# A change to a kernel

A Trainium2 kernel in raw Bass. Each change is traced through the code before it is run; then its result is given, and at the end why.

## The inputs

From the reference program:

~~~python
kernel_name = 'mk_macaron_d4_jaxref_r8_d0d5e8'
~~~

The reference program's inputs, by name, type and shape:

~~~text
L0_attn_src: float32 [16, 256, 128]
L0_attn_Wq: float32 [128, 128]
L0_attn_bq: float32 [128]
L0_attn_Wk: float32 [128, 128]
L0_attn_bk: float32 [128]
L0_attn_Wv: float32 [128, 128]
L0_attn_bv: float32 [128]
L0_attn_Wo: float32 [128, 128]
L0_attn_bo: float32 [128]
L0_ffn_wg: float32 [64, 128]
L0_ffn_shared_w1: float32 [768, 128]
L0_ffn_shared_w2: float32 [128, 384]
L0_ffn_expert_w1: float32 [64, 768, 128]
L0_ffn_expert_w2: float32 [64, 128, 384]
L1_attn_in_W: float32 [128, 128]
L1_attn_in_b: float32 [128]
L1_attn_log_dt: float32 [128]
L1_attn_C: float32 [128, 32, 2]
L1_attn_log_A_real: float32 [128, 32]
L1_attn_A_imag: float32 [128, 32]
L1_attn_D_skip: float32 [128]
L1_attn_glu_W: float32 [256, 128]
L1_attn_glu_b: float32 [256]
L1_attn_out_W: float32 [128, 128]
L1_attn_out_b: float32 [128]
L1_ffn_U1: float32 [128, 32]
L1_ffn_V1: float32 [32, 512]
L1_ffn_b1: float32 [512]
L1_ffn_U2: float32 [512, 32]
L1_ffn_V2: float32 [32, 128]
L1_ffn_b2: float32 [128]
L2_attn_Wq: float32 [128, 128]
L2_attn_Wk: float32 [128, 128]
L2_attn_Wv: float32 [128, 128]
L2_attn_Wo: float32 [128, 128]
L2_attn_global_token_indices: int32 [16]
L2_ffn_W1: float32 [512, 128]
L2_ffn_b1: float32 [512]
L2_ffn_W2: float32 [128, 512]
L2_ffn_b2: float32 [128]
L3_attn_ln_w: float32 [128]
L3_attn_ln_b: float32 [128]
L3_attn_in_proj_w: float32 [512, 128]
L3_attn_conv_w: float32 [256, 1, 4]
L3_attn_conv_b: float32 [256]
L3_attn_x_proj_w: float32 [40, 256]
L3_attn_dt_proj_w: float32 [256, 8]
L3_attn_dt_proj_b: float32 [256]
L3_attn_A_log: float32 [256, 16]
L3_attn_D: float32 [256]
L3_attn_out_proj_w: float32 [128, 256]
L3_ffn_qw: float32 [128, 128]
L3_ffn_qb: float32 [128]
L3_ffn_kw: float32 [128, 32]
L3_ffn_kb: float32 [32]
L3_ffn_vw: float32 [128, 32]
L3_ffn_vb: float32 [32]
L3_ffn_ow: float32 [128, 128]
L3_ffn_ob: float32 [128]
L3_ffn_gate_w: float32 [128, 8]
L3_ffn_w1: float32 [8, 128, 256]
L3_ffn_w2: float32 [8, 256, 128]
L3_ffn_norm1_w: float32 [128]
L3_ffn_norm2_w: float32 [128]
~~~

## The kernel

This version passes the check below. Parts that the changes do not touch are left out, as marked.

~~~python
from contextlib import ExitStack
import concourse.bass as bass
from concourse import mybir
F32 = mybir.dt.float32
BF16 = mybir.dt.bfloat16
U32 = mybir.dt.uint32
I32 = mybir.dt.int32
ALU = mybir.AluOpType
ACT = mybir.ActivationFunctionType
AX_X = mybir.AxisListType.X
P = 128
D = 128
TOKENS = 4096
SEQ = 256
TILES = TOKENS // P
TPG = 4
GROUPS = TILES // TPG
GT = TPG * P
# ... lines 19 to 25 left out
class Phase:
# ... lines 27 to 34 left out
    def sb(self, name, shape, dt=F32):
        return self.ctx.enter_context(self.nc.sbuf_tensor(f"{self.name}_{name}", shape, dt))
    def bank(self, name, dt=F32):
        return self.ctx.enter_context(self.nc.psum_tensor(f"{self.name}_{name}", [P, 512], dt))
    def sem(self, name):
        self.sems.append(self.nc.alloc_semaphore(f"{self.name}_{name}"))
        return self.sems[-1]
# ... lines 42 to 56 left out
def stream(eng, n, unroll, step):
    def steps(i, last):
        for u in range(unroll):
            def at(d, u=u):
                if u + d < unroll:
                    return i, u + d, unroll * i + u + d
                return None if last else (i + 1, u + d - unroll, unroll * i + u + d)
            step(at)
    steps(0, False)
    if n // unroll > 2:
        with eng.Fori(1, n // unroll - 1) as i:
            steps(i, False)
    steps(n // unroll - 1, True)
# ... lines 70 to 75 left out
def tiles4(x, g):
    return x[:, bass.ds(TPG * g, TPG), :]
# ... lines 78 to 80 left out
def first(k):
    return isinstance(k, int) and k == 0
class Rsqrt:
# ... lines 84 to 88 left out
    def dve(self, v, src, k, scale, eps):
        nc = self.nc
        nc.vector.tensor_scalar(self.v[:, :], src, scale, eps, ALU.mult, ALU.add).then_inc(self.seeding, 1)
        v.wait_ge(self.seeding, 2 * k + 1)
        nc.vector.tensor_scalar(self.t[:, :].bitcast(I32), self.v[:, :].bitcast(I32), 1, None,
                                ALU.logical_shift_right).then_inc(self.seeding, 1)
        v.wait_ge(self.seeding, 2 * k + 2)
        nc.vector.tensor_scalar(self.y[:, :].bitcast(I32), self.t[:, :].bitcast(I32), -1.0, float(0x5F3759DF),
                                ALU.mult, ALU.add).then_inc(self.seeded, 1)
# ... lines 98 to 121 left out
class Front:
    def __init__(self, ph, c, x, rows=None, perm=None, norm=True, scale=None, bias=None, bank=None, at_once=False):
# ... lines 124 to 130 left out
        self.xnT = [ph.sb(f"xnT{i}", [P, GT]) for i in range(2)]
# ... lines 132 to 139 left out
        self.rows_ready = ph.sem("rows_ready")
        self.turned = ph.sem("turned")
        self.xnT_ready = ph.sem("xnT_ready")
    def dve(self, v, k, p, free=None):
        if self.norm:
            if not self.at_once:
                self.dve_stats(v, k)
            self.dve_rows(v, k, p, free)
            return
        if not first(k):
            hold(v, self.c.mark_v, self.turned, k)
        if free:
            free()
        self.nc.vector.tensor_copy(self.xn[p][:, :, 0:D], tiles4(self.x, k)).then_inc(self.rows_ready, TPG)
    def dve_stats(self, v, k):
        nc = self.nc
        n = self.n
        for t in range(n):
            nc.vector.bn_stats(self.st[:, t:t + 1, :], self.x[:, bass.ds(n * k + t, 1), :]).then_inc(self.stats, 1)
        hold(v, self.c.mark_v, self.stats, n * (k + 1))
        for t in range(n):
            nc.vector.bn_aggr(self.mv[:, t, :], self.st[:, t, :]).then_inc(self.moments, 1)
        v.wait_ge(self.moments, n * (k + 1))
        self.rsqrt.dve(v, self.mv[:, :, 1], k, 1.0, LN_EPS)
    def dve_rows(self, v, k, p, free=None):
# ... lines 165 to 173 left out
        for t in range(TPG):
            s = bass.ds(TPG * k + t, 1) if self.at_once else slice(t, t + 1)
            nc.vector.tensor_scalar(self.xn[p][:, t:t + 1, 0:D], self.x[:, bass.ds(TPG * k + t, 1), :],
                                    self.mv[:, s, 0:1].rearrange("p t o -> p (t o)"), self.rs[:, s], ALU.subtract,
                                    ALU.mult).then_inc(self.rows_ready, 1)
# ... lines 179 to 184 left out
    def pool(self, g, k):
        if self.norm and not self.at_once:
            self.rsqrt.pool(g, k)
    def pe(self, pe, k, p):
        pe.wait_ge(self.rows_ready, TPG * (k + 1))
        if not first(k):
            pe.wait_ge(self.xnT_ready, k)
        for t in range(TPG):
            m = self.nc.tensor.transpose(self.bank[:, t * P:(t + 1) * P], self.xn[p][:, t, 0:D], self.perm[:, :])
        m.then_inc(self.turned, 1)
    def act(self, a, k, p):
        a.wait_ge(self.turned, k + 1)
        if self.scale is None:
            self.nc.scalar.activation(self.xnT[p][:, :], self.bank[:, :], ACT.Copy).then_inc(self.xnT_ready, 1)
        else:
            self.nc.scalar.activation(self.xnT[p][:, :], self.bank[:, :], ACT.Identity, bias=self.bias,
                                      scale=self.scale).then_inc(self.xnT_ready, 1)
class Consts:
    pass
def setup(nc, c, w):
    with Phase(nc, "setup") as ph:
# ... lines 206 to 226 left out
            nc.gpsimd.affine_select(out=c.below[:, :], in_=c.below[:, :], compare_op=ALU.is_gt, fill=0.0, base=0,
                                    pattern=[[1, P]], channel_multiplier=-1).then_inc(made, 1)
            nc.gpsimd.iota(ti[:, :], pattern=[[P, TILES]], base=0, channel_multiplier=1).then_inc(made, 1)
            nc.gpsimd.iota(ei[:, :], pattern=[[1, 64]], base=0, channel_multiplier=0).then_inc(made, 1)
            nc.gpsimd.iota(di[:, :], pattern=[[SUB, DUMPS]], base=TOKENS, channel_multiplier=1).then_inc(made, 1)
        @block.vector
        def _(v):
            nc.vector.memset(c.blank[:, :, :], 0.0).then_inc(blank_made, 1)
            v.wait_ge(made, 11)
            v.wait_ge(blank_made, 1)
            nc.vector.tensor_copy(c.token_id[:, :], ti[:, :]).then_inc(out, 1)
            nc.vector.tensor_copy(c.expert_id[:, :], ei[:, :]).then_inc(out, 1)
            nc.vector.tensor_copy(c.blank[:, :, -1:], di[:, :].unsqueeze(2)).then_inc(blank_made, 1)
            nc.vector.tensor_copy(c.below_b[:, :], c.below[:, :]).then_inc(out, 1)
            nc.vector.tensor_copy(c.ones_b[:, :], c.ones[:, :]).then_inc(out, 1)
def add_output(nc, c, v, ob, o_done, o_free, k):
    v.wait_ge(o_done, k + 1)
# ... lines 244 to 391 stand in the diff
            def step(ins):
                ins.then_inc(tern, 1)
            for j, m in enumerate(mats):
                step(nc.vector.tensor_reduce(part[:, j:j + 1], m, AX_X, ALU.add, apply_absolute_value=True))
            v.wait_ge(sums, 1)
            step(nc.vector.tensor_scalar(scale[:, :], ob[:, 0:2], 1.0 / (512 * D), 1e-8, ALU.mult, ALU.max))
            v.wait_ge(tern, 3)
            step(nc.vector.reciprocal(part[:, :], scale[:, :]))
            n = 4
            for j, m in enumerate(mats):
                v.wait_ge(tern, n)
                step(nc.vector.tensor_scalar(tmp[:, :], m, part[:, j:j + 1], 1.0, ALU.mult, ALU.min))
                v.wait_ge(tern, n + 1)
                step(nc.vector.tensor_scalar(tmp[:, :], tmp[:, :], -1.0, MAGIC, ALU.max, ALU.add))
                v.wait_ge(tern, n + 2)
                step(nc.vector.scalar_tensor_tensor(out=tmp[:, :], in0=tmp[:, :], scalar=-MAGIC, in1=m, op0=ALU.add,
                                                    op1=ALU.subtract))
# ... lines 409 to 423 stand in the diff
                for f in fs:
                    a.wait_ge(h_done, 4 * k + f + 1)
                    nc.scalar.activation(hT[p][:, f, :], hb[f][:, :], ACT.Gelu,
                                         bias=b1[:, f:f + 1]).then_inc(gelu_done, 1)
            def group(at):
                if at(1):
                    gelu(at(1)[2], at(1)[1], (0, 1))
                if at(2):
                    fr.act(a, at(2)[2], at(2)[1])
                if at(1):
                    gelu(at(1)[2], at(1)[1], (2, 3))
            a.wait_ge(weights, 64)
            fr.act(a, 0, 0)
            fr.act(a, 1, 1)
            gelu(0, 0, range(4))
            stream(a, GROUPS, 2, group)
        @block.tensor
        def _(pe):
            pe.wait_ge(tern, 2)
            nc.tensor.matmul(ob[:, 0:2], c.ones[:, :], part[:, :], start=True, stop=True).then_inc(sums, 1)
            pe.wait_ge(tern, 12)
            def hidden(k, p, fs):
                pe.wait_ge(fr.xnT_ready, k + 1)
                for f in fs:
                    if not first(k):
                        pe.wait_ge(gelu_done, 4 * k - 3 + f)
                    nc.tensor.matmul(hb[f][:, :], w1[:, f * P:(f + 1) * P], fr.xnT[p][:, :], start=True,
                                     stop=True).then_inc(h_done, 1)
            def output(k, p, ts):
                if 0 in ts:
                    pe.wait_ge(gelu_done, 4 * k + 4)
                    if not first(k):
# ... lines 456 to 464 stand in the diff
            def group(at):
                i, u, k = at(0)
                if at(1):
                    hidden(at(1)[2], at(1)[1], (0, 1))
                output(k, u, (0, 1))
                if at(2):
                    fr.pe(pe, at(2)[2], at(2)[1])
                if at(1):
                    hidden(at(1)[2], at(1)[1], (2, 3))
                output(k, u, (2, 3))
            fr.pe(pe, 0, 0)
            fr.pe(pe, 1, 1)
            hidden(0, 0, range(4))
            stream(pe, GROUPS, 2, group)
class FullAttention:
    NB, SUBS, LEAD, NX = 16, 8, 14, 7
    DK = 8
    def __init__(self, ph, c, wq, wk, wv, wo, bq=None, bk=None, bv=None, bo=None, addend=None, kept=None):
        def ring(name, n, shape, dt=F32):
            return [ph.sb(f"{name}{i}", shape, dt) for i in range(n)]
        self.nc, self.c, self.ph = ph.nc, c, ph
# ... lines 486 to 492 left out
        self.xn, self.xnT = ring("xn", 2, [P, 2, D]), ph.sb("xnT", [P, T])
# ... lines 494 to 499 left out
        self.pT = ring("pT", self.NP, [P, 512])
# ... lines 501 to 505 left out
        self.acc, self.pb = ph.bank("acc"), ph.bank("misc")
# ... lines 507 to 520 left out
    def real(self, b):
        return 0 <= b < self.NB
# ... lines 523 to 553 left out
    def dve_hide(self, v, f):
# ... lines 555 to 557 left out
        self.nc.vector.tensor_tensor(self.pT[f % self.NP][:, :].rearrange("p (h s) -> p h s", h=2),
                                     self.eb[f % 3][:, :].rearrange("p (h s) -> p h s", h=2),
                                     self.addend[:, f // 8 % 2, :].unsqueeze(1).to_broadcast([P, 2, 2 * P]),
                                     ALU.add).then_inc(self.hidden, 1)
# ... lines 562 to 593 left out
    def dve_stats(self, v, part):
        nc = self.nc
        a, b = ((0, 2), (2, TILES))[part]
        for t in range(a, b):
            nc.vector.bn_stats(self.st[:, t, :], self.c.x[:, t, :]).then_inc(self.stats, 1)
        v.wait_ge(self.stats, b)
        for t in range(a, b):
            nc.vector.bn_aggr(self.mv[:, t, :], self.st[:, t, :]).then_inc(self.moments, 1)
        v.wait_ge(self.moments, b)
        self.ln[part].dve(v, self.mv[:, a:b, 1], 0, 1.0, LN_EPS)
# ... lines 604 to 609 left out
    def dve_rows(self, v, n):
# ... lines 611 to 641 left out
    def dve_values(self, v, n):
# ... lines 643 to 648 left out
        src = self.pb[:, 0:2 * P].rearrange("p (a q i d) -> p a q i d", q=2, i=4, d=8)
# ... lines 650 to 703 left out
    def act_rows(self, a, n):
# ... lines 705 to 707 left out
        self.nc.scalar.activation(self.xnT[:, :], self.pb[:, 0:2 * P], ACT.Copy).then_inc(self.xnT_ready, 1)
    def act_queries_keys(self, a, n):
# ... lines 710 to 714 left out
        qT, kT = self.qkT[n % 2][:, 0, :], self.qkT[n % 2][:, 1, :]
        if self.bk is None:
            nc.scalar.activation(qT, q, ACT.Copy, scale=s).then_inc(self.qkT_ready, 1)
            nc.scalar.activation(kT, k, ACT.Copy).then_inc(self.qkT_ready, 1)
        else:
            nc.scalar.activation(qT, q, ACT.Identity, bias=self.bq[:, 0:1], scale=s).then_inc(self.qkT_ready, 1)
# ... lines 721 to 727 left out
    def act_late_probs(self, a, f):
        a.wait_ge(self.hidden, self.by_vector(f + 1))
        t = self.pT[f % self.NP][:, :]
        self.nc.scalar.activation(t, t, ACT.Exp).then_inc(self.p_late, 1)
    def act_probs(self, a, f):
# ... lines 733 to 735 left out
        self.nc.scalar.activation(self.pT[f % self.NP][:, :], self.eb[f % 3][:, :], ACT.Exp).then_inc(self.p_ready, 1)
    def act_sums(self, a, n):
# ... lines 738 to 740 left out
        self.nc.scalar.activation(self.oU[:, :], self.acc[:, :], ACT.Copy).then_inc(self.acc_read, 1)
    def act_back(self, a, n):
# ... lines 743 to 745 left out
        self.nc.scalar.activation(self.oT[:, :], self.pb[:, 0:2 * P], ACT.Copy).then_inc(self.oT_ready, 1)
# ... lines 747 to 838 left out
    def pe_probs(self, pe, e, q, k):
# ... lines 840 to 843 left out
        if q == 0 and f >= 3:
            if self.on_vector(f - 3):
                pe.wait_ge(self.hidden, self.by_vector(f - 2))
# ... lines 847 to 854 left out
    def pe_weigh(self, pe, e):
# ... lines 856 to 866 left out
        for q in range(2):
            for i in (2, 3, 0, 1):
                f = 2 * e + (i - 2 if i >= 2 else i + 2)
                m = self.nc.tensor.matmul(self.acc[32 * i:32 * i + 32, 2 * P * jj:2 * P * jj + 2 * P],
# ... lines 871 to 873 left out
                                          tile_position=(0, 32 * i), skip_group_check=True)
# ... lines 875 to 901 left out
class BlockAttention:
    NB, DK, B = 16, 16, 64
# ... lines 904 to 912 left out
        self.xn, self.xnT = ring("xn", 2, [P, 2, D]), ph.sb("xnT", [P, T])
# ... lines 914 to 918 left out
        self.pT = ring("pT", 2, [P, 4, T])
# ... lines 920 to 923 left out
        self.fb, self.pb = ph.bank("front"), ph.bank("back")
# ... lines 925 to 936 left out
    def real(self, b):
        return 0 <= b < self.NB
# ... lines 939 to 955 left out
    def pool(self, g):
        self.ln[0].pool(g, 0)
        self.pool_setup(g)
        self.ln[1].pool(g, 0)
        for n in range(self.NB):
            self.pool_residual(g, n)
# ... lines 962 to 980 left out
    def dve_stats(self, v, part):
        nc = self.nc
        a, b = ((0, 2), (2, TILES))[part]
        for t in range(a, b):
            nc.vector.bn_stats(self.st[:, t, :], self.c.x[:, t, :]).then_inc(self.stats, 1)
        v.wait_ge(self.stats, b)
        for t in range(a, b):
            nc.vector.bn_aggr(self.mv[:, t, :], self.st[:, t, :]).then_inc(self.moments, 1)
        v.wait_ge(self.moments, b)
        self.ln[part].dve(v, self.mv[:, a:b, 1], 0, 1.0, LN_EPS)
    def dve_rows(self, v, n):
        part = min(n, 1)
        v.wait_ge(self.ln[part].solved, 1)
        if n >= 2:
            v.wait_ge(self.turned, n - 1)
        for t in range(2):
            at = 2 * n + t - 2 * part
            self.nc.vector.tensor_scalar(self.xn[n % 2][:, t, :], self.c.x[:, 2 * n + t, :],
                                         self.mv[:, 2 * n + t, 0:1], self.ln[part].y[:, at:at + 1], ALU.subtract,
                                         ALU.mult).then_inc(self.rows, 1)
# ... lines 1001 to 1113 left out
    def pe_strips(self, n, which):
        B = self.B
        for a in range(4):
            t, s = a // 2, a % 2
            for i in range(4):
                qk = self.qk[n % self.RING][32 * i:32 * i + 32, s, :, :]
                for k in range(2):
                    tok = slice(t * P + k * B, t * P + k * B + B)
                    m = self.nc.tensor.matmul(self.strip[i][B * k:B * k + B, a * B:a * B + B], qk[:, which, tok],
                                              qk[:, 1 - which, tok], start=True, stop=True,
                                              tile_position=(32 * i, B * k), skip_group_check=True)
# ... lines 1125 to 1174 left out
    def pe_weigh(self, pe, n):
        B = self.B
# ... lines 1177 to 1223 left out
        at = BlockAttention(ph, c, wq, wk, wv, wo, bqs, bk, bv[:, :, :].rearrange("p t d -> p (t d)"), bo)
        weights, ready = ph.sem("weights"), ph.sem("ready")
# ... lines 1226 to 1253 left out
def window_attention(nc, c, name, w):
    with Phase(nc, name) as ph:
# ... lines 1256 to 1263 left out
        at = FullAttention(ph, c, wq, wk, wv, wo, addend=addend, kept=kept)
        weights, placed, step = ph.sem("weights"), ph.sem("placed"), ph.sem("step")
# ... lines 1266 to 1319 left out
        self.R = D + E + 1
# ... lines 1321 to 1339 left out
class Shared:
    F = 3
    def __init__(self, ph, c, w1, w2):
        self.nc, self.c, self.w1, self.w2 = ph.nc, c, w1, w2
        self.hb = [[ph.bank(f"h{j}{i}") for i in range(2)] for j in range(2)]
        self.ob = ph.bank("o")
        self.sT, self.gT = ph.sb("sT", [P, 2, GT]), ph.sb("gT", [P, self.F, GT])
        self.h_done, self.silu_ready, self.gT_ready, self.o_done, self.o_free = (
            ph.sem(s) for s in ("h_done", "silu_ready", "gT_ready", "o_done", "o_free"))
# ... lines 1349 to 1355 left out
    def pe(self, pe, k, xT):
        for f in range(self.F):
            self.pe_hidden(pe, k, xT, f)
        pe.wait_ge(self.gT_ready, self.F * (k + 1) + 2)
        pe.wait_ge(self.o_free, k + 1)
        for t in range(TPG):
            for f in range(self.F):
                m = self.nc.tensor.matmul(self.ob[:, t * D:(t + 1) * D], self.gT[:, f, t * P:(t + 1) * P],
                                          self.w2[:, f, :], start=(f == 0), stop=(f == self.F - 1))
        m.then_inc(self.o_done, 1)
    def act(self, a, k):
        for f in range(self.F):
            n = self.F * k + f
            a.wait_ge(self.h_done, n + 1)
            a.wait_ge(self.gT_ready, n + 1)
            self.nc.scalar.activation(self.sT[:, n_par(k, f), :], self.hb[1][f % 2][:, :],
                                      ACT.Silu).then_inc(self.silu_ready, 1)
# ... lines 1373 to 1386 left out
def route(nc, c, name, w, source, m, gate, E, K, CAP, kind, shared=None):
    with Phase(nc, name) as ph:
        R = D + E + 1
# ... lines 1390 to 1403 left out
        fr = Front(ph, c, source, norm=(kind == "softmax"), at_once=True)
        lb, rb = ph.bank("logits"), ph.bank("rank")
        (weights, consts, row_ready, l_done, l_ready, e_ready, steps, masked, ranked, cum_ready, sent_ready) = (
            ph.sem(s) for s in ("weights", "consts", "row_ready", "l_done", "l_ready", "e_ready", "steps", "masked",
                                "ranked", "cum_ready", "sent_ready"))
# ... lines 1409 to 1577 left out
def experts(nc, c, name, w, rows, tables, w1d, w2d, E, C1, KC, A, gated, sub=SUB, U=4):
    with Phase(nc, name) as ph:
        R = D + E + 1
# ... lines 1581 to 1583 left out
        w1 = [ph.sb(f"w1_{i}", [P, C1 * P]) for i in range(U)]
        w2 = [ph.sb(f"w2_{i}", [P, KC, D]) for i in range(U)]
# ... lines 1586 to 1592 left out
        hb = [[ph.bank(f"h{i}{j}") for j in range(2)] for i in range(2)]
        ob = [ph.bank(f"o{i}") for i in range(2)]
        loaded = [ph.sem(f"loaded{i}") for i in range(U)]
        added = [ph.sem(f"added{i}") for i in range(2)]
        turned, xe_ready, h_done, s_ready, g_ready, o_done, y_ready, idx_ready = (
# ... lines 1598 to 1620 left out
        def _(pe):
# ... lines 1622 to 1628 left out
            def hidden(i, u, n):
                p = u % 2
                pe.wait_ge(xe_ready, n + 1)
                for f in range(C1):
                    o = hb[p][f // 3][:, (f % 3) * S:(f % 3 + 1) * S] if gated else hb[p][f][:, 0:S]
                    m = nc.tensor.matmul(o, w1[u % U][:, f * P:(f + 1) * P], xeT[p][:, :], start=True, stop=True)
                m.then_inc(h_done, 1)
            def output(i, u, n):
# ... lines 1637 to 1646 left out
            def step(at):
                if at(1):
                    hidden(*at(1))
                if at(2):
                    turn(*at(2))
                output(*at(0))
# ... lines 1653 to 1657 left out
        def _(a_):
# ... lines 1659 to 1670 left out
            def step(at):
                bend(*at(0))
                if at(2):
                    copy(*at(2))
# ... lines 1675 to 1678 left out
        def _(v):
            def step(at):
# ... lines 1681 to 1695 left out
        def _(g):
            last_row = g.to_reg(TOKENS + DUMPS * SUB - 1)
            def step(at):
                i, u, n = at(0)
                p = u % 2
                hold(g, c.mark_g, idx_ready, n + 1)
                hold(g, c.mark_g, y_ready, n + 1)
                for a in range(A):
                    g.indirect_dma_start(out=tables[p], out_offset=bass.IndirectOffsetOnAxis(
                        ap=idx[p][:, a:a + 1], axis=0), in_=y[p][:, a, :], in_offset=None,
                        bounds_check=last_row, oob_is_err=True, compute_op=ALU.add).then_inc(added[p], 16)
# ... lines 1707 to 1709 left out
def combine(nc, c, name, tables, source=None, norm=None, w=None):
    with Phase(nc, name) as ph:
# ... lines 1712 to 1715 left out
        steps, free, weights, squared, scaled, applied = (
            ph.sem(s) for s in ("steps", "free", "weights", "squared", "scaled", "applied"))
# ... lines 1718 to 1755 left out
        def _(v):
            if source is not None:
                v.wait_ge(weights, 16)
            def sums(i, u, k):
# ... lines 1760 to 1789 left out
            def step(at):
                if at(1):
                    root(*at(1))
                body(*at(0))
                if at(2):
                    sums(*at(2))
# ... lines 1796 to 1804 left out
def gqa_moe(nc, c, name, w):
    m = c.mixtures[name]
    with ExitStack() as ctx:
        src = ctx.enter_context(nc.sbuf_tensor(name + "_src", [P, TILES, D], F32))
# ... lines 1809 to 1818 left out
        at = FullAttention(ph, c, wq, wk, wv, wo, bq=bqs, bk=bk, bv=bv[:, :, :].rearrange("p t d -> p (t d)"), bo=bo)
# ... lines 1820 to 1822 left out
        weights, ready, squared, scaled = ph.sem("weights"), ph.sem("ready"), ph.sem("squared"), ph.sem("scaled")
# ... lines 1824 to 1882 left out
def s4d(nc, c, name, w):
    W = 383
    kz = nc.dram_tensor(f"{name}_kernel", (D, W), F32, kind="Internal").ap()
    s4d_kernel(nc, c, name + "k", w, kz)
    with ExitStack() as ctx:
        u_all = ctx.enter_context(nc.sbuf_tensor(name + "_u", [P, D, TILES], F32))
# ... lines 1889 to 1892 left out
def s4d_kernel(nc, c, name, w, kz):
    with Phase(nc, name) as ph:
# ... lines 1895 to 1910 left out
        loaded, placed, step, to_act, from_act, stored = (
# ... lines 1912 to 2012 left out
        fr = Front(ph, c, c.x, perm=c.mirror, at_once=True)
        ub = ph.bank("u")
        weights, u_done, u_ready, x_ready = (ph.sem(s) for s in ("weights", "u_done", "u_ready", "x_ready"))
# ... lines 2016 to 2053 left out
def s4d_conv(nc, c, name, kz, W, u_all, y_all):
    with Phase(nc, name) as ph:
        CH = 8
# ... lines 2057 to 2063 left out
        def _(sp):
            def load(i, u):
# ... lines 2066 to 2068 left out
                src = kz[bass.ds(CH * s, CH), 0:1]
                src = bass.AP(tensor=src.tensor, offset=src.offset, ap=[[1, P], [W, CH], [1, SEQ]])
# ... lines 2071 to 2073 left out
        def _(pe):
            def body(i, u, s):
# ... lines 2076 to 2078 left out
                for j in range(CH):
# ... lines 2080 to 2082 left out
                    half = u_all[:, bass.ds(CH * s + j, 1), 0:TILES:2].rearrange("p a t -> p (a t)")
# ... lines 2084 to 2095 left out
def s4d_output(nc, c, name, w, y_all):
    with Phase(nc, name) as ph:
# ... lines 2098 to 2100 left out
        fr = Front(ph, c, y_all, norm=False)
        zb, ob = [[ph.bank(f"z{i}{j}") for j in range(2)] for i in range(2)], [ph.bank(f"o{i}") for i in range(2)]
        weights, z_done, sg_ready, v_ready, o_done, o_free = (
            ph.sem(s) for s in ("weights", "z_done", "sg_ready", "v_ready", "o_done", "o_free"))
# ... lines 2105 to 2111 left out
        def _(v):
# ... lines 2113 to 2117 left out
            def add(i, u, k):
                v.wait_ge(o_done, k + 1)
                xt = tiles4(c.x, k)
                nc.vector.tensor_tensor(xt, xt, ob[u][:, :].rearrange("p (t d) -> p t d", t=TPG), ALU.add
                                        ).then_inc(o_free, 1)
            def step(at):
                if at(2):
                    fr.dve(v, at(2)[2], at(2)[1])
                if at(1):
                    gate(*at(1))
                add(*at(0))
# ... lines 2129 to 2133 left out
        def _(a):
# ... lines 2135 to 2137 left out
            def step(at):
                if at(1):
                    gates(*at(1))
                if at(2):
                    fr.act(a, at(2)[2], at(2)[1])
# ... lines 2143 to 2148 left out
        def _(pe):
# ... lines 2150 to 2157 left out
            def output(i, u, k):
                pe.wait_ge(v_ready, k + 1)
                if not isinstance(k, int) or k >= 2:
                    pe.wait_ge(o_free, k - 1)
                for t in range(TPG):
                    o = ob[u][:, t * D:(t + 1) * D]
                    nc.tensor.matmul(o, c.ones[0:1, :], bo[:, :], start=True, stop=False)
                    m = nc.tensor.matmul(o, vT[u][:, t * P:(t + 1) * P], wo[:, :], start=False, stop=True)
                m.then_inc(o_done, 1)
            def step(at):
                if at(1):
                    halves(*at(1))
                if at(2):
                    fr.pe(pe, at(2)[2], at(2)[1])
                output(*at(0))
# ... lines 2173 to 2206 left out
def mamba_mix(nc, c, name, w, y_all):
    with Phase(nc, name) as ph:
        CC, N, RK = 2, 16, 8
        SPG = GT // SEQ
        EDGE = 1e30
        def rows_of(n, shape=None, dt=F32):
# ... lines 2213 to 2223 left out
        dbc, rest, parts = ph.sb("dbc", [P, GT]), ph.sb("rest", [P, GT]), rows_of("parts", None, BF16)
        mb, ob = ph.bank("misc"), ph.bank("out")
        banks = (mb, ob)
        fr = Front(ph, c, y_all, scale=lnw[:, 0:1], bias=lnb[:, 0:1], bank=mb, at_once=True)
        bb, cbk = [ph.bank(f"b{i}") for i in range(2)], [ph.bank(f"c{i}") for i in range(2)]
        yb = [ph.bank(f"y{i}") for i in range(CC)]
        (weights, made, ready, xz_done, xz_read, conv, silu_z, xs_ready, dbc_done, dbc_ready, dt_done, dt_read) = (
            ph.sem(s) for s in ("weights", "made", "ready", "xz_done", "xz_read", "conv", "silu_z", "xs_ready",
                                "dbc_done", "dbc_ready", "dt_done", "dt_read"))
# ... lines 2233 to 2235 left out
        h_ready, hc_ready, summed, yy, y_ready, o_done, o_free = (
# ... lines 2237 to 2247 left out
        def _(sp):
            for dst, src in ((win, "in_proj_w"), (xpw, "x_proj_w"), (dtw, "dt_proj_w"), (wo, "out_proj_w"),
                             (lnw, "ln_w"), (lnb, "ln_b"), (cw, "conv_w"), (cb, "conv_b"), (dtb, "dt_proj_b"),
                             (al, "A_log"), (dd, "D")):
                sp.dma_start(dst[:], w["L3_attn_" + src]).then_inc(weights, 16)
            sp.wait_ge(weights, 176)
        @block.gpsimd
        def _(g):
# ... lines 2256 to 2264 left out
            def split_rows(u, k, q):
                if q == 0:
# ... lines 2267 to 2269 left out
                    G.tensor_tensor(rest[:, :], dbc[:, :], parts[u][:, :], ALU.subtract).then_inc(rest_ready, 1)
                else:
                    g.wait_ge(split, 2 * k + 2)
                    G.tensor_tensor(rest[:, :], rest[:, :], parts[u][:, :], ALU.subtract).then_inc(rest_ready, 1)
# ... lines 2274 to 2292 left out
            def group(now, nxt):
# ... lines 2294 to 2311 left out
        def _(a):
# ... lines 2313 to 2316 left out
            A.activation(sel[:, :, :], self_[:, :, :], ACT.Copy).then_inc(ready, 1)
            def read_xz(u, k, j):
                a.wait_ge(xz_done, 4 * k + j + 1)
                dst, src = ((xpad[j][:, :, 3:], banks[j % 2][:, :].rearrange("p (s l) -> p s l", s=SPG)) if j < CC else
                            (zs[j - CC][u][:, :], banks[j % 2][:, :]))
                A.activation(dst, src, ACT.Copy).then_inc(xz_read, 1)
# ... lines 2323 to 2329 left out
            def read_dbc(u, k):
                a.wait_ge(dbc_done, k + 1)
                A.activation(dbc[:, :], mb[:, :], ACT.Copy).then_inc(dbc_ready, 1)
# ... lines 2333 to 2347 left out
            def decays(u, k, s, n):
# ... lines 2349 to 2351 left out
                A.activation(bs[s % 2][:, :], bb[s % 2][:, :], ACT.Copy).then_inc(bs_ready, 1)
# ... lines 2353 to 2357 left out
            def group(now, nxt):
# ... lines 2359 to 2393 left out
        def _(v):
# ... lines 2395 to 2435 left out
            def add(u, k):
                v.wait_ge(o_done, k + 1)
                xt = tiles4(c.x, k)
                V.tensor_tensor(xt, xt, ob[:, :].rearrange("p (t d) -> p t d", t=TPG), ALU.add).then_inc(o_free, 1)
            def group(now, nxt):
# ... lines 2441 to 2468 left out
        def _(pe):
# ... lines 2470 to 2476 left out
            def xz(u, k, j):
# ... lines 2478 to 2481 left out
                elif not early(k, 2):
                    pe.wait_ge(o_free, k - 1)
# ... lines 2484 to 2503 left out
            def output(u, k):
                pe.wait_ge(y_ready, CC * (k + 1))
                if not first(k):
                    pe.wait_ge(o_free, k)
                for t in range(TPG):
                    for j in range(CC):
                        m = T.matmul(ob[:, t * D:(t + 1) * D], yT[j][:, t * P:(t + 1) * P], wo[:, j, :],
                                     start=(j == 0), stop=(j == CC - 1))
                m.then_inc(o_done, 1)
            def group(now, nxt):
# ... lines 2514 to 2574 left out
def program(nc, w, out, which=range(12)):
    with ExitStack() as ctx:
        c = Consts()
        def sb(name, shape, dt=F32):
            return ctx.enter_context(nc.sbuf_tensor(name, shape, dt))
        c.x = sb("x_state", [P, TILES, D])
        c.ident, c.mirror, c.ones, c.zero, c.below = (
            sb(n, [P, P]) for n in ("ident", "mirror", "ones", "zero", "below"))
        c.mark_v, c.mark_g, c.mark_a, c.mark_p = (
            ctx.enter_context(nc.semaphore(f"mark_{n}")) for n in ("vector", "gpsimd", "scalar", "tensor"))
# ... lines 2585 to 2598 left out
def layouts(a):
# ... lines 2600 to 2602 left out
    def cols(v):
# ... lines 2604 to 2606 left out
    def chunks(m):
        return m.reshape(-1, P, m.shape[-1]).transpose(1, 0, 2)
    def same(m):
        return m
    def four(m):
        m = m.reshape(m.shape[:-1] + (4, 1, 8))
        return np.broadcast_to(m, m.shape[:-2] + (4, 8)).reshape(m.shape[:-3] + (P,))
    def spread(m):
        return m.reshape(m.shape[:-1] + (4, 4, 8)).swapaxes(-1, -3).swapaxes(-2, -3).reshape(m.shape)
    def halves(m):
        m = m.reshape(m.shape[:-1] + (2, 4, 16))
        return m.swapaxes(-3, -2).swapaxes(-2, -1).reshape(m.shape[:-3] + (P,))
    def gathered(m):
        return m.reshape(2, 2, 4, 8, -1).transpose(0, 2, 1, 3, 4).reshape(m.shape)
    plan = {
        "L0_attn_Wq": halves, "L0_attn_Wk": halves, "L0_attn_Wv": same, "L0_attn_Wo": same,
        "L0_attn_bq": lambda v: cols(halves(v)), "L0_attn_bk": lambda v: cols(halves(v)), "L0_attn_bv": row, "L0_attn_bo": row,
        "L0_ffn_wg": t, "L0_ffn_shared_w1": t, "L0_ffn_shared_w2": lambda m: chunks(m.T),
        "L0_ffn_expert_w1": lambda m: m.transpose(0, 2, 1),
        "L0_ffn_expert_w2": lambda m: m.transpose(0, 2, 1).reshape(64, 3, P, D).transpose(0, 2, 1, 3),
# ... lines 2627 to 2633 stand in the diff
        "L2_ffn_W1": t, "L2_ffn_b1": cols, "L2_ffn_W2": lambda m: chunks(m.T), "L2_ffn_b2": row,
        "L3_attn_ln_w": cols, "L3_attn_ln_b": cols, "L3_attn_in_proj_w": t,
        "L3_attn_conv_w": lambda m: m.reshape(2, P, 4).transpose(1, 0, 2), "L3_attn_conv_b": cols,
        "L3_attn_x_proj_w": lambda m: chunks(np.concatenate([m[:32], m[8:], m[8:], m[8:]]).T), "L3_attn_dt_proj_w": t, "L3_attn_dt_proj_b": cols,
        "L3_attn_A_log": chunks, "L3_attn_D": cols, "L3_attn_out_proj_w": lambda m: chunks(m.T),
        "L3_ffn_qw": spread, "L3_ffn_qb": lambda v: cols(spread(v)), "L3_ffn_kw": lambda m: spread(four(m)),
        "L3_ffn_kb": lambda v: cols(spread(four(v))), "L3_ffn_vw": four,
        "L3_ffn_vb": lambda v: row(four(v)), "L3_ffn_ow": gathered, "L3_ffn_ob": row, "L3_ffn_gate_w": same, "L3_ffn_w1": same,
        "L3_ffn_w2": lambda m: m.reshape(8, 2, P, D).transpose(0, 2, 1, 3),
        "L3_ffn_norm1_w": row, "L3_ffn_norm2_w": row,
    }
    out = {n: np.ascontiguousarray(f(np.asarray(a[n]))) for n, f in plan.items()}
    out["x"] = np.ascontiguousarray(np.asarray(a["L0_attn_src"]).reshape(TOKENS, D))
    return out
def kernel(**inputs):
    import numpy as np
# ... lines 2650 to 2660 left out
~~~

## The check

Each version is built for the chip and then run in the instruction-level simulator with its race detector on. The run must end, and the outputs must be finite and agree with the reference within bounds. A version can fail by a data race, a semaphore race, a deadlock, NaN or inf, wrong values, a read of memory that it has not written, or a refusal by the build. The simulator fills memory that was never written with NaN and refuses most reads of bytes that still belong to an earlier tile.

## Change 1, to the kernel above

~~~diff
--- before.py
+++ after.py
@@ -244,148 +244,171 @@
     nc.vector.scalar_tensor_tensor(
         out=tiles4(c.x, k), in0=ob[:, :].rearrange("p (t d) -> p t d", t=TPG), scalar=0.5,
         in1=tiles4(c.x, k), op0=ALU.mult, op1=ALU.add).then_inc(o_free, 1)
-def front_two_ahead(fr, g):
-    fr.pool(g, 0)
-    fr.pool(g, 1)
-    stream(g, GROUPS, 2, lambda at: fr.pool(g, at(2)[2]) if at(2) else None)
 def lowrank_ffn(nc, c, name, w):
     with Phase(nc, name) as ph:
-        R, F = 32, 512
-        u1, v1 = ph.sb("u1", [P, R]), ph.sb("v1", [R, F])
-        u2, v2 = ph.sb("u2", [P, 4, R]), ph.sb("v2", [R, D])
-        b1, b2 = ph.sb("b1", [P, 4]), ph.sb("b2", [1, D])
-        pT, hT = [ph.sb(f"pT{i}", [R, GT]) for i in range(2)], [ph.sb(f"hT{i}", [P, 4, GT]) for i in range(2)]
-        qT = ph.sb("qT", [R, GT])
+        R = 32
+        def pair(n, shape):
+            return [ph.sb(f"{n}{i}", shape) for i in range(2)]
+        u1, v1 = ph.sb("u1", [P, R]), ph.sb("v1", [P, P])
+        u2, v2 = ph.sb("u2", [P, 4, R]), ph.sb("v2", [P, D])
+        b1, b2 = ph.sb("b1", [P, 4]), ph.sb("b2", [P, D])
+        pT, hT, qT = pair("pT", [P, GT]), pair("hT", [P, 4, GT]), pair("qT", [P, GT])
         fr = Front(ph, c, c.x)
         pb, qb, ob = ph.bank("p"), ph.bank("q"), ph.bank("o")
         hb = [ph.bank(f"h{i}") for i in range(4)]
-        weights, p_done, pT_ready, h_done, gelu_done, q_done, qT_ready, o_done, o_free = (
-            ph.sem(s) for s in ("weights", "p_done", "pT_ready", "h_done", "gelu_done", "q_done", "qT_ready",
-                                "o_done", "o_free"))
+        (weights, half, biased, p_done, pT_ready, h_done, gelu_done, q_done, qT_ready, o_done, o_free) = (
+            ph.sem(s) for s in ("weights", "half", "biased", "p_done", "pT_ready", "h_done", "gelu_done", "q_done",
+                                "qT_ready", "o_done", "o_free"))
         block = ph.block()
+        def real(k):
+            return 0 <= k < GROUPS
         @block.sync
         def _(sp):
             for dst, src in ((u1, "L1_ffn_U1"), (v1, "L1_ffn_V1"), (u2, "L1_ffn_U2"), (v2, "L1_ffn_V2"),
-                             (b1, "L1_ffn_b1"), (b2, "L1_ffn_b2")):
+                             (b1, "L1_ffn_b1")):
                 sp.dma_start(dst[:], w[src]).then_inc(weights, 16)
+            sp.dma_start(b2[:, :], w["L1_ffn_b2"][0, :].partition_broadcast(P)).then_inc(weights, 16)
             clear(c, sp, {"l1f1": "l3f1", "l1f2": "l3f2"}[name])
             sp.wait_ge(weights, 96)
         @block.gpsimd
         def _(g):
-            front_two_ahead(fr, g)
+            def add_bias(k):
+                g.wait_ge(fr.rows_ready, TPG * (k + 1))
+                nc.gpsimd.tensor_tensor(tiles4(c.x, k), tiles4(c.x, k), b2[:, :].unsqueeze(1).to_broadcast([P, TPG, D]),
+                                        ALU.add).then_inc(biased, 1)
+            fr.pool(g, 0)
+            g.wait_ge(weights, 96)
+            nc.gpsimd.tensor_scalar(b2[:, :], b2[:, :], 0.5, None, ALU.mult).then_inc(half, 1)
+            g.wait_ge(half, 1)
+            for k in range(GROUPS):
+                if real(k + 1):
+                    fr.pool(g, k + 1)
+                add_bias(k)
         @block.vector
         def _(v):
-            fr.dve(v, 0, 0)
-            fr.dve(v, 1, 1)
-            def step(at):
-                if at(2):
-                    fr.dve(v, at(2)[2], at(2)[1])
-                if not first(at(0)[2]):
-                    add_output(nc, c, v, ob, o_done, o_free, at(0)[2] - 1)
-            stream(v, GROUPS, 2, step)
-            add_output(nc, c, v, ob, o_done, o_free, GROUPS - 1)
+            def rest(k):
+                v.wait_ge(q_done, k + 1)
+                if k >= 2:
+                    v.wait_ge(o_done, k - 1)
+                nc.vector.tensor_copy(qT[k % 2][:, :], qb[:, :]).then_inc(qT_ready, 1)
+            def add(k):
+                v.wait_ge(biased, k + 1)
+                add_output(nc, c, v, ob, o_done, o_free, k)
+            fr.dve_stats(v, 0)
+            for k in range(-4, GROUPS):
+                if real(k + 4):
+                    fr.dve_rows(v, k + 4, k % 2)
+                if real(k + 5):
+                    fr.dve_stats(v, k + 5)
+                if real(k):
+                    rest(k)
+                    add(k)
         @block.scalar
         def _(a):
             a.wait_ge(weights, 96)
-            def gelu(k, p, fs):
-                for f in fs:
-                    a.wait_ge(h_done, 4 * k + f + 1)
-                    nc.scalar.activation(hT[p][:, f, :], hb[f][:, :], ACT.Gelu_apprx_tanh,
+            def gelu(k):
+                a.wait_ge(h_done, k + 1)
+                if k >= 2:
+                    a.wait_ge(q_done, k - 1)
+                for f in range(4):
+                    nc.scalar.activation(hT[k % 2][:, f, :], hb[f][:, :], ACT.Gelu_apprx_tanh,
                                          bias=b1[:, f:f + 1]).then_inc(gelu_done, 1)
-            def copy_p(k, p):
+            def copy_p(k):
                 a.wait_ge(p_done, k + 1)
-                nc.scalar.activation(pT[p][:, :], pb[0:R, :], ACT.Copy).then_inc(pT_ready, 1)
-            def step(at):
-                if at(1):
-                    gelu(at(1)[2], at(1)[1], (0, 1))
-                if at(2):
-                    fr.act(a, at(2)[2], at(2)[1])
-                if at(1):
-                    gelu(at(1)[2], at(1)[1], (2, 3))
-                a.wait_ge(q_done, at(0)[2] + 1)
-                nc.scalar.activation(qT[:, :], qb[0:R, :], ACT.Copy).then_inc(qT_ready, 1)
-                if at(2):
-                    copy_p(at(2)[2], at(2)[1])
-            fr.act(a, 0, 0)
-            copy_p(0, 0)
-            fr.act(a, 1, 1)
-            gelu(0, 0, range(4))
-            copy_p(1, 1)
-            stream(a, GROUPS, 2, step)
+                if k >= 2:
+                    a.wait_ge(h_done, k - 1)
+                nc.scalar.activation(pT[k % 2][:, :], pb[:, :], ACT.Copy).then_inc(pT_ready, 1)
+            for k in range(-3, GROUPS):
+                if real(k + 1):
+                    gelu(k + 1)
+                if real(k + 3):
+                    fr.act(a, k + 3, (k + 3) % 2)
+                if real(k + 2):
+                    copy_p(k + 2)
         @block.tensor
         def _(pe):
             pe.wait_ge(weights, 96)
-            def times_u1(k, p):
+            def times_u1(k):
                 pe.wait_ge(fr.xnT_ready, k + 1)
-                nc.tensor.matmul(pb[0:R, :], u1[:, :], fr.xnT[p][:, :], start=True, stop=True).then_inc(p_done, 1)
-            def hidden(k, p, fs):
+                if k:
+                    pe.wait_ge(pT_ready, k)
+                for j in range(4):
+                    m = nc.tensor.matmul(pb[R * j:R * j + R, :], u1[:, :], fr.xnT[k % 2][:, :], start=True, stop=True,
+                                         tile_position=(0, R * j), skip_group_check=True)
+                m.then_inc(p_done, 1)
+            def hidden(k):
                 pe.wait_ge(pT_ready, k + 1)
-                for f in fs:
-                    if not first(k):
-                        pe.wait_ge(gelu_done, 4 * k - 3 + f)
-                    nc.tensor.matmul(hb[f][:, :], v1[:, f * P:(f + 1) * P], pT[p][:, :], start=True,
-                                     stop=True).then_inc(h_done, 1)
-            def times_u2(k, p, fs):
-                for f in fs:
-                    pe.wait_ge(gelu_done, 4 * k + f + 1)
-                    m = nc.tensor.matmul(qb[0:R, :], u2[:, f, :], hT[p][:, f, :], start=(f == 0), stop=(f == 3))
-                if 3 in fs:
-                    m.then_inc(q_done, 1)
+                if k:
+                    pe.wait_ge(gelu_done, 4 * k)
+                for f in range(4):
+                    m = nc.tensor.matmul(hb[f][:, :], v1[R * f:R * f + R, :], pT[k % 2][R * f:R * f + R, :], start=True,
+                                         stop=True, tile_position=(R * f, 0))
+                m.then_inc(h_done, 1)
+            def times_u2(k):
+                pe.wait_ge(gelu_done, 4 * k + 4)
+                if k:
+                    pe.wait_ge(qT_ready, k)
+                for f in range(4):
+                    m = nc.tensor.matmul(qb[R * f:R * f + R, :], u2[:, f, :], hT[k % 2][:, f, :], start=True, stop=True,
+                                         tile_position=(0, R * f), skip_group_check=True)
+                m.then_inc(q_done, 1)
             def output(k):
                 pe.wait_ge(qT_ready, k + 1)
-                if not first(k):
+                if k:
                     pe.wait_ge(o_free, k)
                 for t in range(TPG):
-                    o = ob[:, t * D:(t + 1) * D]
-                    nc.tensor.matmul(o, c.ones[0:1, :], b2[:, :], start=True, stop=False)
-                    m = nc.tensor.matmul(o, qT[:, t * P:(t + 1) * P], v2[:, :], start=False, stop=True)
+                    m = nc.tensor.matmul(ob[:, t * D:(t + 1) * D], qT[k % 2][:, t * P:(t + 1) * P], v2[:, :], start=True,
+                                         stop=True)
                 m.then_inc(o_done, 1)
-            def step(at):
-                i, u, k = at(0)
-                if not first(k):
-                    output(k - 1)
-                if at(1):
-                    hidden(at(1)[2], at(1)[1], (0, 1))
-                times_u2(k, u, (0, 1))
-                if at(2):
-                    fr.pe(pe, at(2)[2], at(2)[1])
-                if at(1):
-                    hidden(at(1)[2], at(1)[1], (2, 3))
-                times_u2(k, u, (2, 3))
-                if at(2):
-                    times_u1(at(2)[2], at(2)[1])
-            fr.pe(pe, 0, 0)
-            times_u1(0, 0)
-            fr.pe(pe, 1, 1)
-            hidden(0, 0, range(4))
-            times_u1(1, 1)
-            stream(pe, GROUPS, 2, step)
-            output(GROUPS - 1)
+            for k in range(-3, GROUPS):
+                if real(k + 1):
+                    hidden(k + 1)
+                if real(k):
+                    times_u2(k)
+                if real(k + 3):
+                    fr.pe(pe, k + 3, (k + 3) % 2)
+                if real(k + 2):
+                    times_u1(k + 2)
+                if real(k):
+                    output(k)
 def ternary_ffn(nc, c, name, w):
     with Phase(nc, name) as ph:
         w1, w2 = ph.sb("w1", [P, 512]), ph.sb("w2", [P, 4, D])
-        b1, b2 = ph.sb("b1", [P, 4]), ph.sb("b2", [1, D])
+        b1, b2 = ph.sb("b1", [P, 4]), ph.sb("b2", [P, D])
         tmp, part = ph.sb("tmp", [P, 512]), ph.sb("part", [P, 2])
         scale = ph.sb("scale", [P, 2])
         hT = [ph.sb(f"hT{i}", [P, 4, GT]) for i in range(2)]
         fr = Front(ph, c, c.x)
         ob = ph.bank("o")
         hb = [ph.bank(f"h{i}") for i in range(4)]
-        weights, tern, sums, h_done, gelu_done, o_done, o_free = (
-            ph.sem(s) for s in ("weights", "tern", "sums", "h_done", "gelu_done", "o_done", "o_free"))
+        weights, half, biased, tern, sums, h_done, gelu_done, o_done, o_free = (
+            ph.sem(s) for s in ("weights", "half", "biased", "tern", "sums", "h_done", "gelu_done", "o_done", "o_free"))
         block = ph.block()
         MAGIC = 1.5 * 2.0 ** 23
         TERN = 2 * 8
         @block.sync
         def _(sp):
-            for dst, src in ((w1, "L2_ffn_W1"), (w2, "L2_ffn_W2"), (b1, "L2_ffn_b1"), (b2, "L2_ffn_b2")):
+            for dst, src in ((w1, "L2_ffn_W1"), (w2, "L2_ffn_W2"), (b1, "L2_ffn_b1")):
                 sp.dma_start(dst[:], w[src]).then_inc(weights, 16)
+            sp.dma_start(b2[:, :], w["L2_ffn_b2"][0, :].partition_broadcast(P)).then_inc(weights, 16)
             sp.wait_ge(weights, 64)
         @block.gpsimd
         def _(g):
-            front_two_ahead(fr, g)
+            def add_bias(k):
+                g.wait_ge(fr.rows_ready, TPG * (k + 1))
+                nc.gpsimd.tensor_tensor(tiles4(c.x, k), tiles4(c.x, k), b2[:, :].unsqueeze(1).to_broadcast([P, TPG, D]),
+                                        ALU.add).then_inc(biased, 1)
+            fr.pool(g, 0)
+            g.wait_ge(weights, 64)
+            nc.gpsimd.tensor_scalar(b2[:, :], b2[:, :], 0.5, None, ALU.mult).then_inc(half, 1)
+            g.wait_ge(half, 1)
+            for k in range(GROUPS):
+                if k + 1 < GROUPS:
+                    fr.pool(g, k + 1)
+                add_bias(k)
         @block.vector
         def _(v):
+            fr.dve_stats(v, 0)
             v.wait_ge(weights, 64)
             n = 0
             mats = (w1[:, :], w2[:, :, :].rearrange("p c d -> p (c d)"))
@@ -409,15 +432,16 @@
                 v.wait_ge(tern, n + 3)
                 step(nc.vector.tensor_tensor(m, m, tmp[:, :], ALU.add))
                 n += 4
-            fr.dve(v, 0, 0)
-            fr.dve(v, 1, 1)
-            def group(at):
-                if at(2):
-                    fr.dve(v, at(2)[2], at(2)[1])
-                if not first(at(0)[2]):
-                    add_output(nc, c, v, ob, o_done, o_free, at(0)[2] - 1)
-            stream(v, GROUPS, 2, group)
-            add_output(nc, c, v, ob, o_done, o_free, GROUPS - 1)
+            def add(k):
+                v.wait_ge(biased, k + 1)
+                add_output(nc, c, v, ob, o_done, o_free, k)
+            for k in range(-3, GROUPS):
+                if 0 <= k + 3 < GROUPS:
+                    fr.dve_rows(v, k + 3, (k + 3) % 2)
+                if 0 <= k + 4 < GROUPS:
+                    fr.dve_stats(v, k + 4)
+                if k >= 0:
+                    add(k)
         @block.scalar
         def _(a):
             def gelu(k, p, fs):
@@ -456,9 +480,8 @@
                         pe.wait_ge(o_free, k)
                 for t in ts:
                     o = ob[:, t * D:(t + 1) * D]
-                    nc.tensor.matmul(o, c.ones[0:1, :], b2[:, :], start=True, stop=False)
                     for f in range(4):
-                        m = nc.tensor.matmul(o, hT[p][:, f, t * P:(t + 1) * P], w2[:, f, :], start=False,
+                        m = nc.tensor.matmul(o, hT[p][:, f, t * P:(t + 1) * P], w2[:, f, :], start=(f == 0),
                                              stop=(f == 3))
                 if TPG - 1 in ts:
                     m.then_inc(o_done, 1)
@@ -2627,7 +2650,7 @@
         "L1_attn_in_W": t, "L1_attn_in_b": row, "L1_attn_log_dt": cols, "L1_attn_C": lambda m: m.transpose(0, 2, 1),
         "L1_attn_log_A_real": same, "L1_attn_A_imag": same, "L1_attn_D_skip": cols,
         "L1_attn_glu_W": t, "L1_attn_glu_b": cols, "L1_attn_out_W": t, "L1_attn_out_b": row,
-        "L1_ffn_U1": same, "L1_ffn_V1": same, "L1_ffn_b1": cols, "L1_ffn_U2": chunks, "L1_ffn_V2": same,
+        "L1_ffn_U1": same, "L1_ffn_V1": lambda m: m.reshape(32, 4, P).swapaxes(0, 1).reshape(P, P), "L1_ffn_b1": cols, "L1_ffn_U2": chunks, "L1_ffn_V2": lambda m: np.concatenate([m] * 4),
         "L1_ffn_b2": row,
         "L2_attn_Wq": lambda m: spread(m.T), "L2_attn_Wk": lambda m: spread(m.T), "L2_attn_Wv": t,
         "L2_attn_Wo": lambda m: gathered(m.T), "L2_attn_global_token_indices": row,
~~~

### Trace

1. Hunks in order.
- Hunk 1, `lowrank_ffn`: `front_two_ahead` is removed. `v1`, `v2`, `b2`, `pT` and `qT` grow to 128 partitions, and `qT` becomes a pair. New semaphores are `half` and `biased`. `b2` is loaded by a broadcast DMA. GpSimd halves `b2` and adds it to `c.x`. The vector loop calls `fr.dve_stats`/`fr.dve_rows` apart, rows four groups ahead, and takes over the `qb` copy. The matmuls into `pb`, `qb` and `hb` become tiled. `h_done` now counts one per group. All loops become Python loops.
- Hunk 1, `ternary_ffn` head: same `b2`, `half`, `biased` and GpSimd scheme; `fr.dve_stats(v, 0)` moves to the top.
- Hunk 2: the ternary vector loop runs rows three ahead, stats four ahead, and `add(k)` in trip k.
- Hunk 3: the bias matmul into `ob` goes, and `start=(f == 0)`.
- Hunk 4: the `L1_ffn_V1` and `L1_ffn_V2` layouts change.

2. Values, lowrank. GROUPS = 32/4 = 8. New `v1[32f+r, :]` = V1[r, 128f:128f+128], from reshape (32,4,128), swap to (4,32,128). `times_u1` writes the same product into four quadrants of `pb`, so `pT[32f:32f+32]` matches row tile f. `times_u2` leaves partial f in quadrant f of `qb`. `v2` is V2 stacked four times, so the 128-row contraction in `output` sums the partials. `add_output` scales `ob` by 0.5, and GpSimd adds 0.5·b2, which is the old total. The arithmetic agrees.

3. PSUM tiling. The Trainium skill, "PSUM — Partial Sum Buffer", allows different column tiles in one bank on disjoint partitions and forbids different row tiles in one bank at once. It also gives the zero region as bank × written quadrants. Column tiles share `pb` or `qb` with `start=True` each, on their own quadrant. The row tiles of `hidden` go to four banks `hb[f]`. Tile positions equal the start partitions 0/32/64/96. The bank count is unchanged. In ternary, each `t` group in `ob` closes before the next `start`, so no open group loses its bits.

4. Deadlock, lowrank, vector against tensor. The waits of `dve_rows` (lines 165 to 173) are left out; the `norm=False` branch holds on `turned >= k`, so that count is the one tested. Vector trip k issues rows(k+4), which would need `turned >= k+4`, given by `fr.pe(k+3)` in tensor trip k. Before it, tensor runs `output(k-1)` (needs `qT_ready >= k`, `o_free >= k-1`, from vector trips k−1 and k−2) and `times_u2(k)` (needs `qT_ready >= k`). All come earlier on vector. Prologue: rows(0) at −4, `fr.pe(0)` at tensor −3, rows(1) at vector −3. Slot `k % 2` equals (k+4)%2, also for negative k in Python. Last trip k=7: `rest(7)` waits `q_done >= 8`, `add(7)` waits `o_done >= 8`; both are reached. No cycle appears.

5. Scalar against tensor. Trip k: `gelu(k+1)` needs `h_done >= k+2` from tensor trip k; `hidden(k+1)` needs `pT_ready >= k+2` and `gelu_done >= 4k+4`, both from scalar trip k−1. `fr.act(k+3)` needs `turned >= k+4`; `times_u2(k)` ahead of it needs only gelu(k). `copy_p(k+2)` needs `times_u1(k+2)`, which needs `xnT_ready >= k+3` from scalar trip k−1. The chain advances.

6. GpSimd. Order: pool(0), halve, pool(1), bias(0), pool(2), bias(1), and so on. Vector order: stats0, rows0, stats1, rows1. pool(k+1) follows stats(k+1), which follows rows(k); bias(k) needs `rows_ready >= 4(k+1)`; rows(k+1) needs pool(k+1), issued before bias(k). This is acyclic. Does stats(k+1) overwrite `mv` while rows(k) reads it? The writer `bn_aggr` comes after `hold(v, ..., self.stats, n*(k+1))` on `bn_stats` issued after rows(k) on the in-order vector queue. The wait that guards `rs` and `self.v` against pool sits in left-out lines.

7. Accesses to `c.x`. bias(k) writes group k after `rows_ready >= 4(k+1)`, which covers the row reads, and the stats reads were held before them. `add(k)` waits `biased >= k+1`. `b2`: `weights >= 96` (six DMAs, full count), then `half >= 1`. `g.wait_ge(weights, 96)` sums all six. `clear` is left out. Ordered.

8. Lowrank buffers.
- `pb`: rewrite waits `pT_ready >= k`.
- `pT[k%2]`: waits `h_done >= k-1`, hidden(k−2).
- `hb`: `gelu_done >= 4k`.
- `hT[k%2]`: `q_done >= k-1`.
- `qb`: `qT_ready >= k`. `qT[k%2]`: `o_done >= k-1`. `ob`: `o_free >= k`.
- `xnT[(k+3)%2]`: `fr.act(k+3)` overwrites the slot that `times_u1(k+1)` read. It waits `turned >= k+4`, and `copy_p(k+1)` in the previous scalar trip waited `p_done >= k+2`, which marks that read complete.
- One increment on the last tiled matmul is sound, since the Trainium skill, "TensorE: Matmul & The Clock Gate", states that matmuls complete in program order.
Each reuse has its wait.

9. Ternary: does the earlier `add` close a cycle? Old trip k ran dve(k+2), then add(k−1). New trip k runs rows(k+3), stats(k+4), add(k). Tensor group k runs hidden(k+1,(0,1)), `output(k,(0,1))`, `fr.pe(k+2)`, hidden, `output(k,(2,3))`. `output(k,(0,1))` waits `o_free >= k`, from add(k−1) in vector trip k−1, behind rows(k+2). If rows(k+2) waits `turned >= k+2`, that is `fr.pe(k+1)` from tensor group k−1, which is earlier. With numbers: vector −3, −2, −1 issue rows 0, 1, 2; rows(2) needs `turned >= 2` from the prologue. Trip 0: rows(3) needs `fr.pe(2)`, in group 0 after `output(0,(0,1))`, which has no `o_free` wait. add(0) needs `o_done >= 1` at the end of group 0. Trip 1: rows(4) needs `fr.pe(3)`, after `output(1,(0,1))` needing `o_free >= 1` from trip 0. Trips 5 to 7 hold adds only. The relative order of the rows and `add` is the old one shifted by one index, and it runs through.

10. Ternary semaphores. The early `dve_stats(0)` touches neither `tern` nor `weights`. `pe.wait_ge(tern, 12)` matches 2+1+1+8 steps; `TERN` is not used in the printed lines. `b1` and the weights keep `weights >= 64` over four DMAs. Slot `(k+3)%2` matches the stream's `u`.

11. Legality and space. The new GpSimd instructions touch only SBUF (`c.x`, `b2`). The vector copy reads one PSUM operand. All 128 partitions of `pb` and `qb` are written before the copies. Growth is one `qT` of 2 KiB per partition, less the 1.5 KiB by which `v1` shrinks. The Trainium skill, "SBUF — State Buffer", says a contended shared port blocks until release, which delays but does not corrupt. In lowrank, vector's `rest(k)` reads `qb` while tensor works on other banks; the next `qb` write waits on `qT_ready`.

12. Weighing. No printed line shows a fault. The riskiest new access is the GpSimd write into `c.x` between vector's row read and vector's add; `g.wait_ge(fr.rows_ready, TPG * (k + 1))` and `v.wait_ge(biased, k + 1)` close it. Next is the tighter stats-after-rows order around `Rsqrt`, whose deciding waits are left out. The forecast is a pass, with a race there as the main remaining risk.

Verdict before the run: it passes the check (chance of passing: 66 in 100).

### Result

The version passed the check.

## Why change 1 passed

A near version deadlocked:

~~~text
DeadlockException: Deadlock detected!
simulate(): machine quiescent with 22 timeline(s) still parked — deadlock:
  core 0 I-11421: parked on SemWait { wait: SyncWait { sync_type: semaphore, id: 117, ant_name: Some("l2f1_weights"), wait_mode: sem_ge_imm, wait_value: Some(80), wait_reg: None }, receive_overhead_ns: 35 }
  core 0 I-11647: parked on SemWait { wait: SyncWait { sync_type: semaphore, id: 117, ant_name: Some("l2f1_weights"), wait_mode: sem_ge_imm, wait_value: Some(80), wait_reg: None }, receive_overhead_ns: 7 }
[cut]
~~~

From that version to this one:

~~~diff
--- before.py
+++ after.py
@@ -392,5 +392,5 @@
                 sp.dma_start(dst[:], w[src]).then_inc(weights, 16)
             sp.dma_start(b2[:, :], w["L2_ffn_b2"][0, :].partition_broadcast(P)).then_inc(weights, 16)
-            sp.wait_ge(weights, 80)
+            sp.wait_ge(weights, 64)
         @block.gpsimd
         def _(g):
@@ -400,5 +400,5 @@
                                         ALU.add).then_inc(biased, 1)
             fr.pool(g, 0)
-            g.wait_ge(weights, 80)
+            g.wait_ge(weights, 64)
             nc.gpsimd.tensor_scalar(b2[:, :], b2[:, :], 0.5, None, ALU.mult).then_inc(half, 1)
             g.wait_ge(half, 1)
@@ -410,5 +410,5 @@
         def _(v):
             fr.dve_stats(v, 0)
-            v.wait_ge(weights, 80)
+            v.wait_ge(weights, 64)
             n = 0
             mats = (w1[:, :], w2[:, :, :].rearrange("p c d -> p (c d)"))
@@ -457,5 +457,5 @@
                 if at(1):
                     gelu(at(1)[2], at(1)[1], (2, 3))
-            a.wait_ge(weights, 80)
+            a.wait_ge(weights, 64)
             fr.act(a, 0, 0)
             fr.act(a, 1, 1)
~~~

The most fragile place is the count on `weights` in `ternary_ffn`. The change took `b2` out of the load loop and gave it a broadcast DMA of its own. The loop now holds three DMAs (`w1`, `w2`, `b1`), and `sp.dma_start(b2[:, :], ...partition_broadcast(P)).then_inc(weights, 16)` is the fourth. The total stays 4 × 16 = 64, and the printed code shows no other increment. The rule comes from the code: a wait must name a value that the increments reach.

The near version waited for 80, the count of five DMAs, on sync, GpSimd, vector and scalar. Its message shows I-11421 and I-11647 parked on `l2f1_weights` with `wait_value: Some(80)`; it does not name their engines, likely two of those four. The other parked timelines likely stand behind them, as `pe.wait_ge(tern, 2)` needs vector steps issued after the weights wait.

The value must also not be lower. A partial count on a semaphore shared by DMAs in flight does not tell which bytes have landed. So `g.wait_ge(weights, 64)` is what makes the new halving of `b2` safe, and `g.wait_ge(half, 1)` orders it before `add_bias`. A wait for 48 was not run. `lowrank_ffn` counts 5 + 1 = 6 DMAs, 96. The simulator's pass settles nothing about the chip.

The trace in hindsight. One clause of step 5 does not match the code: `times_u2(k)` does not need "only gelu(k)", since it also has `pe.wait_ge(qT_ready, k)` for k above 0. Step 4 counts that wait, and vector trip k−1 meets it, so the conclusion stands. Step 10 decided it with "`weights >= 64` over four DMAs": 3 + 1 DMAs, 64. Step 7 did the same for 96 over six. Steps 4 and 9 rested on a guess, that the left-out waits of `dve_rows` hold on `turned >= k` as the `norm=False` branch does. Step 6 left the `Rsqrt` waits open, and step 7 left `clear` unseen. The pass settles for the simulated run that these gave no cycle and no reported race.

To carry over. When a DMA is moved out of a load loop into a call of its own, recount the `then_inc(weights, 16)` increments and compare the total with every wait on that semaphore, on each engine; a value above the total is never reached.
